# A change to a kernel

A Trainium2 kernel in raw Bass. Each change is traced through the code before it is run; then its result is given, and at the end why.

## The inputs

From the reference program:

~~~python
kernel_name = 'mk_prb_d1_jaxref_r8_b42707'
_drawn_inputs = setup_inputs
def setup_inputs(seed: int=0):
    np.random.seed(seed)
    _w = jnp.asarray
    def _L0_attn_setup():
        import jax, jax.numpy as jnp
        import numpy as np
        B, T, D, R = (4, 256, 128, 32)
        key = jax.random.key(seed)
        kx, ku = jax.random.split(key)
        x = jax.random.normal(kx, (B, T, D), dtype=jnp.float32)
        U = jax.random.normal(ku, (D, R), dtype=jnp.float32) * 0.05
        return {'x': x, 'U': U}
    _L0_attn_in = _L0_attn_setup()
    def _L0_ffn_setup():
        import jax, jax.numpy as jnp
        import numpy as np
        B, S, H = (4, 256, 128)
        E, K = (8, 2)
        I_R, I_S = (4 * H, 8 * H)
        CAP_FACTOR = 1.25
        SCALE = 1.0
        key = jax.random.key(seed)
        ks = jax.random.split(key, 9)
        std = 0.02
        return {'x': jax.random.normal(ks[0], (B, S, H), jnp.float32), 'router_w': std * jax.random.normal(ks[1], (E, H), jnp.float32), 'rg': std * jax.random.normal(ks[2], (E, H, I_R), jnp.float32), 'ru': std * jax.random.normal(ks[3], (E, H, I_R), jnp.float32), 'rd': std * jax.random.normal(ks[4], (E, I_R, H), jnp.float32), 'sg': std * jax.random.normal(ks[5], (H, I_S), jnp.float32), 'su': std * jax.random.normal(ks[6], (H, I_S), jnp.float32), 'sd': std * jax.random.normal(ks[7], (I_S, H), jnp.float32)}
    _L0_ffn_in = _L0_ffn_setup()
    _d = {'L0_attn_x': _L0_attn_in['x'], 'L0_attn_U': _L0_attn_in['U'], 'L0_ffn_router_w': _L0_ffn_in['router_w'], 'L0_ffn_rg': _L0_ffn_in['rg'], 'L0_ffn_ru': _L0_ffn_in['ru'], 'L0_ffn_rd': _L0_ffn_in['rd'], 'L0_ffn_sg': _L0_ffn_in['sg'], 'L0_ffn_su': _L0_ffn_in['su'], 'L0_ffn_sd': _L0_ffn_in['sd']}
    _x0 = _d['L0_attn_x']
    _d['L0_attn_x'] = jax.random.normal(jax.random.fold_in(jax.random.key(seed), 1), (4, 512, 128), dtype=_x0.dtype)
    del _x0
    return _d
def setup_inputs(seed=0):
    import zlib
    import numpy as np
    out = dict(_drawn_inputs(seed))
    spreads = {}
    factors = {'L0_attn_U': 8.0,
     'L0_ffn_router_w': 8.0,
     'L0_ffn_rg': 8.0,
     'L0_ffn_ru': 8.0,
     'L0_ffn_rd': 8.0,
     'L0_ffn_sg': 6.802,
     'L0_ffn_su': 6.762,
     'L0_ffn_sd': 6.765}
    for name, (base, spread) in spreads.items():
        noise = np.random.default_rng([zlib.crc32(name.encode()), seed]).standard_normal(out[name].shape)
        drawn = base * np.exp(spread * noise) if base else spread * noise
        out[name] = jnp.asarray(drawn.astype(out[name].dtype))
    for name, factor in factors.items():
        out[name] = (out[name] * factor).astype(out[name].dtype)
    return out
~~~

## The kernel

This version passes the check below. Parts that the changes do not touch are left out, as marked.

~~~python
from contextlib import ExitStack
import concourse.bass as bass
from concourse import mybir
ALU = mybir.AluOpType
ACT = mybir.ActivationFunctionType
AX_X = mybir.AxisListType.X
F32 = mybir.dt.float32
F32R = mybir.dt.float32r
BF16 = mybir.dt.bfloat16
I32 = mybir.dt.int32
P = 128
LN_EPS = 1e-5
RMS_EPS = 1.1920928955078125e-07
CAP_FACTOR = 1.25
TOP_K = 2
def moe_attention_kernel(nc, x_in, U_in, rw_in, rg_in, ru_in, rd_in, sg_in, su_in, sd_in, out):
    B, S, D = x_in.shape
    R = U_in.shape[1]
    E, _, IR = rg_in.shape
    IS = sg_in.shape[1]
    assert D == P and S == 512 and R == 32 and TOP_K == 2
    T = B * S
    NT = T // P
    TG = S // P
    CAP = max(int(CAP_FACTOR * T / E), 1)
    CR = IR // P
    CS = IS // P
    ZROW = E * CAP
    TAIL = CAP - 2 * P
    assert 0 < TAIL <= P and E <= 8
    EARLY = B - 1
    RW = D + 2
    XB = 5
    def block_job(b):
        return b if b < EARLY else b + E
    def block_chunk(b):
        return CS * b if b < EARLY else CS * b + CR * E
    def expert_job(e):
        return EARLY + e
    def expert_chunk(e):
        return CS * EARLY + CR * e
    slots_dram = nc.dram_tensor("slots_dram", (E * CAP, RW), F32).ap()
    routed_dram = nc.dram_tensor("routed_dram", (2 * T, D), F32).ap()
    x_v = x_in.rearrange("b (t p) d -> b p t d", p=P)
    out_v = out.rearrange("b (t p) d -> b p t d", p=P)
    routed_v = routed_dram.rearrange("(k b t p) d -> k b p t d", k=2, b=B, p=P)
    with ExitStack() as ctx:
        def sb(name, shape, dt=F32):
            return ctx.enter_context(nc.sbuf_tensor(name, shape, dt))
        def sem(name):
            return ctx.enter_context(nc.semaphore(name))
        acc = sb("acc", [P, NT, D])
# ... lines 53 to 73 left out
        rw_raw = sb("rw_raw", [E, D])
        rwT = sb("rwT", [P, 2 * E], F32R)
        U_raw = sb("U_raw", [P, R])
        U_hi = sb("U_hi", [P, 3, R], F32R)
        U_lo = sb("U_lo", [P, 3, R], F32R)
# ... lines 79 to 84 left out
        stats = sb("stats", [P, NT, 6])
        mv = sb("mv", [P, NT, 2])
        ve = sb("ve", [P, 2, NT])
# ... lines 88 to 91 left out
        rstd = sb("rstd", [P, 2, NT])
        nmr = sb("nmr", [P, NT])
        std = sb("std", [P, NT])
        rms = sb("rms", [P, NT])
        lg = sb("lg", [P, NT, 2 * E])
# ... lines 97 to 114 left out
        sw_raw = sb("sw_raw", [P, 2, IS])
        sw_hi = sb("sw_hi", [P, 2, IS], F32R)
# ... lines 117 to 132 left out
        bank = [ctx.enter_context(nc.psum_tensor(f"bank{i}", [P, 512], F32)) for i in range(8)]
# ... lines 134 to 138 left out
        rw_ps = bank[4][:, 64:64 + E]
        lg_ps = bank[5][:, 0:NT * 2 * E].rearrange("p (t c) -> p t c", t=NT)
# ... lines 141 to 143 left out
        x_in_s = [sem(f"x_loaded{g}") for g in range(B)]
        rw_loaded, U_loaded = sem("rw_loaded"), sem("U_loaded")
        sw_loaded = [sem(f"sw_loaded{h}") for h in range(2)]
# ... lines 147 to 164 left out
        ve_ready = sem("ve_ready")
        root_ready = sem("root_ready")
        rstd_ready, nmr_ready = sem("rstd_ready"), sem("nmr_ready")
        xn_ready = sem("xn_ready")
        xn_ready_act = sem("xn_ready_act")
        rwT_turned, rwT_hi_s, rwT_ready = sem("rwT_turned"), sem("rwT_hi_s"), sem("rwT_ready")
        U_hi_s, U_ready = sem("U_hi_s"), sem("U_ready")
        xnT_turned, xnT_hi_s, xnT_ready = sem("xnT_turned"), sem("xnT_hi_s"), sem("xnT_ready")
        lg_done, lg_copied = sem("lg_done"), sem("lg_copied")
# ... lines 174 to 182 left out
        sw_hi_s, sw_ready = sem("sw_hi_s"), sem("sw_ready")
# ... lines 184 to 191 left out
        def _(sp):
            def load_expert_weights(e, s):
                sp.dma_start(ew_raw[:, s, 0, :], rg_in[e]).then_inc(ew_loaded[s], 16)
                sp.dma_start(ew_raw[:, s, 1, :], ru_in[e]).then_inc(ew_loaded[s], 16)
            def load_down(e, s):
                sp.dma_start(rd[:, s, :, :], rd_in[e].rearrange("(c p) d -> p c d", p=P)
                             ).then_inc(rd_loaded[s], 16)
            def load_slots(e, s):
                rows = slots_dram[e * CAP:(e + 1) * CAP, :]
                sp.dma_start(xg[:, e % XB, 0:2, :], rows[0:2 * P, :].rearrange("(p r) d -> p r d", r=2)
                             ).then_inc(xg_loaded[s], 16)
                sp.dma_start(xg[0:TAIL, e % XB, 2, :], rows[2 * P:CAP, :]).then_inc(xg_loaded[s], 16)
            sp.dma_start(acc[:, 0:TG, :], x_v[0]).then_inc(x_in_s[0], 16)
            sp.dma_start(rw_raw[:, :], rw_in).then_inc(rw_loaded, 16)
            sp.dma_start(U_raw[:, :], U_in).then_inc(U_loaded, 16)
            for g in range(1, B):
                sp.dma_start(acc[:, TG * g:TG * g + TG, :], x_v[g]).then_inc(x_in_s[g], 16)
            for h in range(2):
                cols = slice(IS // 2 * h, IS // 2 * (h + 1))
                sp.dma_start(sw_raw[:, 0, cols], sg_in[:, cols]).then_inc(sw_loaded[h], 16)
                sp.dma_start(sw_raw[:, 1, cols], su_in[:, cols]).then_inc(sw_loaded[h], 16)
            sp.wait_ge(fill_set, 1)
            sp.wait_ge(fill_zeroed, 1)
            sp.dma_start(slots_dram.rearrange("(p a) d -> p a d", p=P),
                         fill[:, :].rearrange("p (o d) -> p o d", o=1).to_broadcast([P, E * CAP // P, RW])
                         ).then_inc(zero_filled, 16)
            sp.dma_start(sd[:, :, :], sd_in.rearrange("(c p) d -> p c d", p=P)).then_inc(sd_loaded, 16)
            sp.wait_ge(xn_ready, B)
            sp.wait_ge(xn_ready_act, B)
            sp.dma_start(row2[:, :, 2:RW], xn).then_inc(row2_copied, 16)
            for e in range(2):
# ... lines 223 to 247 left out
            for g in range(B - 1):
                sp.wait_ge(summed, g + 1)
                sp.dma_start(out_v[g], acc[:, TG * g:TG * g + TG, :]).then_inc(out_written, 16)
            sp.wait_ge(block_added, B)
            sp.dma_start(out_v[B - 1], acc[:, TG * (B - 1):NT, :]).then_inc(out_written, 16)
            sp.wait_ge(out_written, 16 * B)
        @block.gpsimd
        def _(pool):
            steps = [0]
            def after(ins):
                steps[0] += 1
                ins.then_inc(pool_step, 1)
                pool.wait_ge(pool_step, steps[0])
            G = nc.gpsimd
            G.iota(fill[:, 1:2].bitcast(I32), pattern=[[0, 1]], base=2 * T, channel_multiplier=0
# ... lines 263 to 271 left out
            G.iota(part_i[:, :], pattern=[[0, 1]], base=0, channel_multiplier=1)
            G.affine_select(out=seg[:, :].rearrange("p (e t) -> p e t", e=E),
                            in_=ones_f[:, 0:E * NT].rearrange("p (e t) -> p e t", e=E),
                            compare_op=ALU.is_gt, fill=0.0, base=0,
                            pattern=[[0, E], [1, NT]], channel_multiplier=0).then_inc(consts, 1)
            pool.wait_ge(consts, 1)
            after(G.memset(yL[3 * R:3 * R + 2, :].bitcast(F32), 1.0))
            G.iota(row1[:, :, 1].bitcast(I32), pattern=[[P, NT]], base=0, channel_multiplier=1)
            G.iota(row2[:, :, 1].bitcast(I32), pattern=[[P, NT]], base=T, channel_multiplier=1)
            pool.wait_ge(U_hi_s, 1)
            for j in range(3):
                last = G.tensor_tensor(U_lo[:, j, :], U_raw[:, :], U_hi[:, j, :].bitcast(F32), ALU.subtract)
            last.then_inc(U_ready, 1)
            for i in range(CS // 2):
                cols = slice(2 * P * i, 2 * P * (i + 1))
                pool.wait_ge(sw_hi_s, i + 1)
                G.tensor_tensor(sw_lo[:, :, cols], sw_raw[:, :, cols], sw_hi[:, :, cols].bitcast(F32),
                                ALU.subtract).then_inc(sw_ready, 1)
            pool.wait_ge(zero_filled, 16)
            pool.wait_ge(xn_ready, B)
            pool.wait_ge(xn_ready_act, B)
            pool.wait_ge(row2_copied, 16)
            pool.wait_ge(wgt_ready, 1)
            pool.wait_ge(slots_ready, 1)
            for t in range(NT):
                for k, row in enumerate((row1, row2)):
                    G.indirect_dma_start(
                        slots_dram, bass.IndirectOffsetOnAxis(slot_i[:, k, t:t + 1], 0), row[:, t, 0:RW], None,
                        bounds_check=E * CAP - 1, oob_is_err=False).then_inc(scattered, 16)
            def split_weights(e):
                pool.wait_ge(ew_hi_s, 2 * (e + 1))
                G.tensor_tensor(ew_lo[:, e % 2, :, :], ew_raw[:, e % 2, :, :],
                                ew_hi[:, e % 2, :, :].bitcast(F32), ALU.subtract).then_inc(ew_ready, 1)
            def write_routed(e):
                pool.wait_ge(eo_ready, e + 1)
                for r in range(3):
                    n = P if r < 2 else TAIL
                    G.indirect_dma_start(
                        routed_dram, bass.IndirectOffsetOnAxis(xg[0:n, e % XB, r, 1:2].bitcast(I32), 0),
                        eo[0:n, e % 2, r, :], None,
                        bounds_check=2 * T - 1, oob_is_err=False).then_inc(eo_written[e % 2], 16)
            split_weights(0)
            split_weights(1)
            pool.wait_ge(routed_zeroed, 16)
            for e in range(1, E):
                if e + 1 < E:
                    split_weights(e + 1)
                write_routed(e - 1)
            write_routed(E - 1)
        @block.scalar
        def _(act):
            C = nc.scalar
            def root_of(gs):
                ts = slice(TG * gs[0], TG * (gs[-1] + 1))
                act.wait_ge(ve_ready, gs[0] // 2 + 1)
                C.activation(root[:, :, ts], ve[:, :, ts], ACT.Sqrt, scale=0.25).then_inc(root_ready, 1)
            def normalize(g):
                act.wait_ge(nmr_ready, g // 2 + 1)
                for t in range(TG * g + TG // 2, TG * g + TG):
                    last = C.activation(xn[:, t, :], acc[:, t, :], ACT.Identity, bias=nmr[:, t:t + 1],
                                        scale=rstd[:, 0, t:t + 1])
                last.then_inc(xn_ready_act, 1)
            def turned_hi(g):
                act.wait_ge(xnT_turned, g + 1)
                C.copy(xnT_hi[:, S * g:S * g + S], turn_b[g % 2][:, :]).then_inc(xnT_hi_s, 1)
            def y_hi(g):
                cols = slice(S * g, S * g + S)
                act.wait_ge(y_done, g + 1)
                C.copy(yL[0:3 * R, cols], turn_b[g % 2][0:3 * R, :])
                C.copy(yR[0:3 * R, cols], turn_b[g % 2][0:3 * R, :]).then_inc(y_hi_s, 1)
                C.activation(ysq[:, cols], turn_b[g % 2][0:R, :], ACT.Square).then_inc(ysq_ready, 1)
            def n_hi(g):
                act.wait_ge(n_done, g + 1)
                if g > 0:
                    act.wait_ge(y_ready, g)
                C.copy(nhi[3 * R:3 * R + 2, :], turn_b[g % 2][3 * R:3 * R + 2, :]).then_inc(nhi_ready, 1)
            def exps(b):
                act.wait_ge(nb_done, b + 1)
                C.mul(nbias[:, TG * b:TG * b + TG], nb_ps[:, :, 0], 2.0).then_inc(nb_copied, 1)
                for j in range(TG):
                    t = TG * b + j
                    act.wait_ge(score_done, t + 1)
                    if j == 0:
                        act.wait_ge(nb_copied, b + 1)
                        if b >= 2:
                            act.wait_ge(att_done, 2 * (b - 1))
                    C.activation(probs[:, b % 2, j, :], bank[j][:, :], ACT.Exp,
                                 bias=nbias[:, t:t + 1], scale=2.0).then_inc(prob_ready, 1)
            def silu_chunk(q, n):
                act.wait_ge(chunk_done, q + 1)
                if q >= 2:
                    act.wait_ge(hid_ready, q - 1)
                C.activation(silu[:, q % 2, 0:n], gate_b[q % 2][:, 0:n], ACT.Silu).then_inc(silu_ready, 1)
            def round_weights(e, w):
                if w == 0:
                    act.wait_ge(ew_loaded[e % 2], 32 * (e // 2 + 1))
                    if e >= 2:
                        act.wait_ge(chunk_done, expert_chunk(e - 1))
                C.copy(ew_hi[:, e % 2, w, :], ew_raw[:, e % 2, w, :]).then_inc(ew_hi_s, 1)
            def slots_hi(e):
                act.wait_ge(xg_turned, e + 1)
                if e >= 2:
                    act.wait_ge(chunk_done, expert_chunk(e - 1))
                C.copy(xgT_hi[:, e % 2, :], turn_b[e % 2][:, 0:CAP]).then_inc(xg_hi_s, 1)
            def expert_out(e):
                act.wait_ge(job_done, expert_job(e) + 1)
                if e >= 2:
                    act.wait_ge(eo_written[e % 2], 48 * (e // 2))
                for r in range(3):
                    n = P if r < 2 else TAIL
                    last = C.activation(eo[0:n, e % 2, r, :], down_b[expert_job(e) % 2][0:n, D * r:D * r + D],
                                        ACT.Copy, scale=xg[0:n, e % XB, r, 0:1])
                last.then_inc(eo_ready, 1)
            act.wait_ge(U_loaded, 16)
            for j in range(3):
                last = C.copy(U_hi[:, j, :], U_raw[:, :])
            last.then_inc(U_hi_s, 1)
            act.wait_ge(rwT_turned, 1)
            C.copy(rwT[:, 0:E], rw_ps).then_inc(rwT_hi_s, 1)
            def round_shared(i):
                cols = slice(2 * P * i, 2 * P * (i + 1))
                act.wait_ge(sw_loaded[2 * i * P // (IS // 2)], 32)
                C.copy(sw_hi[:, :, cols], sw_raw[:, :, cols]).then_inc(sw_hi_s, 1)
            root_of((0, 1))
            normalize(0)
            normalize(1)
            turned_hi(0)
            round_shared(0)
            root_of((2, 3))
            turned_hi(1)
            normalize(2)
            normalize(3)
            round_shared(1)
            turned_hi(2)
            turned_hi(B - 1)
            for i in range(B - 2, CS // 2):
                round_shared(i)
                if i == B - 2:
                    act.wait_ge(lg_done, B)
                    C.copy(lg[:, :, :], lg_ps).then_inc(lg_copied, 1)
            for c in range(CS):
                silu_chunk(c, S)
                if c == 1:
                    y_hi(0)
                if c == 3:
                    y_hi(1)
                if c == 4:
                    n_hi(0)
            act.wait_ge(e2_asked, 1)
            C.activation(e2[:, :], m2[:, :], ACT.Exp).then_inc(e2_ready, 1)
            exps(0)
            n_hi(1)
            y_hi(2)
            n_hi(2)
            y_hi(3)
            exps(1)
# ... lines 428 to 432 left out
            for b in range(1, EARLY):
                for c in range(CS):
                    silu_chunk(block_chunk(b) + c, S)
            slots_hi(0)
            for e in range(E):
# ... lines 438 to 450 left out
        def _(dve):
            steps = [0]
            V = nc.vector
            def mark(ins):
                steps[0] += 1
                ins.then_inc(dve_step, 1)
            def settle():
                dve.wait_ge(dve_step, steps[0])
            def then(ins):
                mark(ins)
                settle()
            V.memset(fill[:, 0:1], 0.0)
            V.memset(fill[:, 2:RW], 0.0).then_inc(fill_zeroed, 1)
            V.memset(half[:, :], -0.5)
            V.memset(ones_bf[:, :], 1.0)
            V.memset(row1[:, :, RW:RW + 1], 1.0)
            dve.wait_ge(consts, 1)
            V.tensor_copy(e_ids[:, :], e_ids_i[:, :])
            then(V.tensor_scalar(row97[:, :], part_i[:, :], float(3 * R + 1), -1.0, ALU.is_equal, ALU.mult))
            then(V.tensor_copy(slot0[:, :, :], slot0_i[:, :, :]))
            V.tensor_scalar(slot_end[:, :, :], slot0[:, :, :], float(CAP), None, ALU.add
                            ).then_inc(dve_const, 1)
            def stats_of(gs):
                ts = slice(TG * gs[0], TG * (gs[-1] + 1))
                for g in gs:
                    dve.wait_ge(x_in_s[g], 16)
                    for t in range(TG * g, TG * g + TG):
                        last = V.bn_stats(stats[:, t, :], acc[:, t, :])
                then(last)
                for t in range(ts.start, ts.stop):
                    last = V.bn_aggr(mv[:, t, :], stats[:, t, :])
                then(last)
                V.tensor_scalar(ve[:, 0, ts], mv[:, ts, 1], LN_EPS, None, ALU.add)
                V.tensor_scalar(ve[:, 1, ts], mv[:, ts, 1], 1.0 + RMS_EPS, LN_EPS * RMS_EPS, ALU.mult, ALU.add
                                ).then_inc(ve_ready, 1)
            def rstd_of(gs):
                ts = slice(TG * gs[0], TG * (gs[-1] + 1))
                n = gs[0] // 2 + 1
                dve.wait_ge(root_ready, n)
                then(V.reciprocal(nw_a[:, :, ts], root[:, :, ts]))
                then(V.tensor_tensor(nw_b[:, :, ts], nw_a[:, :, ts], ve[:, :, ts], ALU.mult))
                then(V.scalar_tensor_tensor(out=nw_c[:, :, ts], in0=nw_b[:, :, ts], scalar=0.25,
                                            in1=root[:, :, ts], op0=ALU.mult, op1=ALU.add))
                V.reciprocal(rstd[:, :, ts], nw_c[:, :, ts]).then_inc(rstd_ready, 1)
                dve.wait_ge(rstd_ready, n)
                V.scalar_tensor_tensor(out=nmr[:, ts], in0=mv[:, ts, 0], scalar=-1.0, in1=rstd[:, 0, ts],
                                       op0=ALU.mult, op1=ALU.mult).then_inc(nmr_ready, 1)
            def normalize(g):
                for t in range(TG * g, TG * g + TG // 2):
                    last = V.tensor_scalar(xn[:, t, :], acc[:, t, :], mv[:, t, 0:1], rstd[:, 0, t:t + 1],
                                           ALU.subtract, ALU.mult)
                last.then_inc(xn_ready, 1)
            def turned_lo(g):
                cols = slice(S * g, S * g + S)
                dve.wait_ge(xnT_hi_s, g + 1)
                V.tensor_tensor(xnT_lo[:, cols], turn_b[g % 2][:, :], xnT_hi[:, cols].bitcast(F32),
                                ALU.subtract).then_inc(xnT_ready, 1)
            stats_of((0, 1))
            rstd_of((0, 1))
            normalize(0)
            normalize(1)
            dve.wait_ge(rwT_hi_s, 1)
            V.tensor_tensor(rwT[:, E:2 * E], rw_ps, rwT[:, 0:E].bitcast(F32), ALU.subtract
                            ).then_inc(rwT_ready, 1)
            stats_of((2, 3))
            turned_lo(0)
            rstd_of((2, 3))
            normalize(2)
            normalize(3)
            turned_lo(1)
            dve.wait_ge(rstd_ready, B // 2)
            mark(V.tensor_tensor(std[:, :], ve[:, 0, :], rstd[:, 0, :], ALU.mult))
            turned_lo(2)
            settle()
            mark(V.tensor_tensor(rms[:, :], std[:, :], rstd[:, 1, :], ALU.mult))
            turned_lo(3)
            settle()
            def per_token(ap):
                return ap.rearrange("p (t o) -> p t o", o=1).to_broadcast([P, NT, E])
            ids = e_ids[:, :].rearrange("p (o e) -> p o e", o=1).to_broadcast([P, NT, E])
            def route_logits():
                dve.wait_ge(lg_copied, 1)
                then(V.tensor_tensor(z2[:, :, :], lg[:, :, 0:E], lg[:, :, E:2 * E], ALU.add))
                then(V.tensor_tensor(z[:, :, :], z2[:, :, :], per_token(rms[:, :]), ALU.mult))
                mark(V.tensor_reduce(m1[:, :], z[:, :, :], AX_X, ALU.max))
            def route_best():
                settle()
                then(V.tensor_tensor(z2[:, :, :], z[:, :, :], per_token(m1[:, :]), ALU.subtract))
                then(V.tensor_scalar(z[:, :, :], z2[:, :, :], -87.5, None, ALU.max))
                mark(V.tensor_scalar(z2[:, :, :], z[:, :, :], 0.0, float(E), ALU.is_lt, ALU.mult))
            def route_first():
                settle()
                then(V.tensor_tensor(key[:, :, :], z2[:, :, :], ids, ALU.add))
                then(V.tensor_reduce(i1[:, :], key[:, :, :], AX_X, ALU.min))
                mark(V.tensor_tensor(chosen[:, 0, :, :], ids, per_token(i1[:, :]), ALU.is_equal))
            def route_next():
                settle()
                then(V.scalar_tensor_tensor(out=z2[:, :, :], in0=chosen[:, 0, :, :], scalar=-1000.0, in1=z[:, :, :],
                                            op0=ALU.mult, op1=ALU.add))
                V.tensor_reduce(m2[:, :], z2[:, :, :], AX_X, ALU.max).then_inc(e2_asked, 1)
                dve.wait_ge(e2_asked, 1)
                mark(V.tensor_tensor(key[:, :, :], z2[:, :, :], per_token(m2[:, :]), ALU.is_lt))
            def route_second():
                settle()
                then(V.scalar_tensor_tensor(out=z2[:, :, :], in0=key[:, :, :], scalar=float(E), in1=ids,
                                            op0=ALU.mult, op1=ALU.add))
                mark(V.tensor_reduce(i2[:, :], z2[:, :, :], AX_X, ALU.min))
            def route_chosen():
                settle()
                then(V.tensor_tensor(chosen[:, 1, :, :], ids, per_token(i2[:, :]), ALU.is_equal))
                V.tensor_tensor(sel[:, :, :].rearrange("p e t -> p t e"), chosen[:, 0, :, :], chosen[:, 1, :, :], ALU.add
                                ).then_inc(sel_ready, 1)
            def route_slots():
                flat = lambda a: a.rearrange("p e t -> p (e t)")
                dve.wait_ge(rank_done, 1)
                then(V.tensor_tensor_scan(flat(incl[:, :, :]), seg[:, :], tot_ps, 0.0, ALU.mult, ALU.add))
                V.tensor_tensor(pos[:, :, :], incl[:, :, :], rank_ps, ALU.add).then_inc(pos_ready, 1)
                dve.wait_ge(pos_ready, 1)
                then(V.tensor_tensor(over[:, :, :], pos[:, :, :], slot_end[:, :, :], ALU.is_ge))
                then(V.scalar_tensor_tensor(out=flat(slot[:, :, :]), in0=flat(over[:, :, :]),
                                            scalar=float(2 * ZROW), in1=flat(pos[:, :, :]),
                                            op0=ALU.mult, op1=ALU.add))
                for k in range(2):
                    last = V.tensor_tensor(pick[:, k, :, :], chosen[:, k, :, :],
                                           slot[:, :, :].rearrange("p e t -> p t e"), ALU.mult)
                then(last)
                then(V.tensor_reduce(slot_f[:, :, :], pick[:, :, :, :], AX_X, ALU.add))
                V.tensor_scalar(slot_i[:, :, :], slot_f[:, :, :], float(ZROW), None, ALU.min
                                ).then_inc(slots_ready, 1)
            def route_weights():
                dve.wait_ge(e2_ready, 1)
                then(V.tensor_scalar(e2p[:, :], e2[:, :], 1.0, None, ALU.add))
                then(V.reciprocal(row1[:, :, 0], e2p[:, :]))
                V.tensor_tensor(row2[:, :, 0], row1[:, :, 0], e2[:, :], ALU.mult).then_inc(wgt_ready, 1)
            def y_lo(g):
                cols = slice(S * g, S * g + S)
                ps = turn_b[g % 2]
                dve.wait_ge(y_hi_s, g + 1)
                V.tensor_tensor(yR[R:2 * R, cols], ps[R:2 * R, :], yL[R:2 * R, cols].bitcast(F32),
                                ALU.subtract)
                V.tensor_tensor(yL[2 * R:3 * R, cols], ps[2 * R:3 * R, :],
                                yR[2 * R:3 * R, cols].bitcast(F32), ALU.subtract)
            def n_lo(g):
                cols = slice(S * g, S * g + S)
                dve.wait_ge(nhi_ready, g + 1)
                V.scalar_tensor_tensor(out=yR[3 * R:3 * R + 2, cols], in0=nhi[3 * R:3 * R + 2, :].bitcast(F32),
                                       scalar=row97[3 * R:3 * R + 2, 0:1],
                                       in1=turn_b[g % 2][3 * R:3 * R + 2, :],
                                       op0=ALU.mult, op1=ALU.add).then_inc(y_ready, 1)
            def add_attention(b, h):
                dve.wait_ge(att_done, 2 * b + h + 1)
                o = down_b[h][:, 0:2 * (D + 1)].rearrange("p (r c) -> p r c", r=2)
                t = TG * b + 2 * h
                then(V.reciprocal(rden[:, t:t + 2], o[:, :, D]))
                for r in range(2):
                    last = V.scalar_tensor_tensor(out=acc[:, t + r, :], in0=o[:, r, 0:D],
                                                  scalar=rden[:, t + r:t + r + 1], in1=acc[:, t + r, :],
                                                  op0=ALU.mult, op1=ALU.add)
                last.then_inc(att_added, 1)
            def mult_chunk(q, n, hid):
                dve.wait_ge(silu_ready, q + 1)
                V.tensor_tensor(hid, up_b[q % 2][:, 0:n], silu[:, q % 2, 0:n], ALU.mult).then_inc(hid_ready, 1)
            def slots_lo(e):
                dve.wait_ge(xg_hi_s, e + 1)
                V.tensor_tensor(xgT_lo[:, e % 2, :], turn_b[e % 2][:, 0:CAP],
                                xgT_hi[:, e % 2, :].bitcast(F32), ALU.subtract).then_inc(xg_ready, 1)
            def block_sum(b):
                dve.wait_ge(job_done, block_job(b) + 1)
                if b == B - 1:
                    dve.wait_ge(summed, B)
                elif b > 0:
                    dve.wait_ge(att_added, 2 * (b + 1))
                a = acc[:, TG * b:TG * b + TG, :].rearrange("p t d -> p (t d)")
                V.tensor_tensor(a, down_b[block_job(b) % 2][:, :], a, ALU.add).then_inc(block_added, 1)
            def mult_of_block(b, c):
                if b >= 2 and c == 0:
                    dve.wait_ge(job_done, block_job(b - 2) + 1)
                mult_chunk(block_chunk(b) + c, S, hid_s[:, b % 2, c, :])
            def add_routed(g):
                if g < B - 1:
                    dve.wait_ge(block_added, g + 1)
                dve.wait_ge(routed_loaded[g], 32)
                ts = slice(TG * g, TG * g + TG)
                then(V.tensor_tensor(acc[:, ts, :], routed[0][:, ts, :], acc[:, ts, :], ALU.add))
                V.tensor_tensor(acc[:, ts, :], routed[1][:, ts, :], acc[:, ts, :], ALU.add
                                ).then_inc(summed, 1)
            route_logits()
            mult_of_block(0, 0)
            route_best()
            mult_of_block(0, 1)
            route_first()
            mult_of_block(0, 2)
            route_next()
            mult_of_block(0, 3)
            route_second()
            route_chosen()
            mult_of_block(0, 4)
            y_lo(0)
            mult_of_block(0, 5)
            n_lo(0)
            mult_of_block(0, 6)
            mult_of_block(0, 7)
            route_slots()
            route_weights()
            y_lo(1)
            n_lo(1)
            y_lo(2)
            block_sum(0)
            dve.wait_ge(block_added, 1)
            n_lo(2)
            y_lo(3)
            add_attention(0, 0)
            n_lo(3)
# ... lines 664 to 667 left out
            for b in range(1, EARLY):
                for c in range(CS):
                    mult_of_block(b, c)
                if b >= 2:
                    block_sum(b - 1)
            slots_lo(0)
            for e in range(E):
                if e + 1 < E:
                    slots_lo(e + 1)
                if e >= 2:
                    dve.wait_ge(job_done, expert_job(e - 2) + 1)
                for c in range(CR):
                    mult_chunk(expert_chunk(e) + c, CAP, hid_e[:, e % 2, c, :])
# ... lines 681 to 688 left out
        def _(pe):
            M = nc.tensor.matmul
            def parts(o, w_hi, w_lo, m_hi, m_lo):
                M(o, w_hi, m_hi, start=True, stop=False)
                M(o, w_hi, m_lo, start=False, stop=False)
                return M(o, w_lo, m_hi, start=False, stop=True)
            def turn(g):
                pe.wait_ge(xn_ready, g + 1)
                pe.wait_ge(xn_ready_act, g + 1)
                if g >= 2:
                    pe.wait_ge(xnT_ready, g - 1)
                for j in range(TG):
                    last = nc.tensor.transpose(turn_b[g % 2][:, P * j:P * j + P], xn[:, TG * g + j, :],
                                               ident[:, :])
                last.then_inc(xnT_turned, 1)
            def logits(g):
                pe.wait_ge(xnT_ready, g + 1)
                for t in range(TG * g, TG * g + TG):
                    M(lg_ps[:, t, :], xnT_hi[:, P * t:P * t + P], rwT[:, :], start=True, stop=False)
                    last = M(lg_ps[:, t, :], xnT_lo[:, P * t:P * t + P], rwT[:, :], start=False, stop=True)
                last.then_inc(lg_done, 1)
            def project(g):
                cols = slice(S * g, S * g + S)
                if g < 2:
                    pe.wait_ge(xnT_ready, B + g - 1)
                else:
                    pe.wait_ge(y_ready, g - 1)
                parts(turn_b[g % 2][0:3 * R, :], U_hi[:, :, :].rearrange("p j r -> p (j r)"),
                      U_lo[:, :, :].rearrange("p j r -> p (j r)"), xnT_hi[:, cols], xnT_lo[:, cols]
                      ).then_inc(y_done, 1)
            def norms(g):
                pe.wait_ge(ysq_ready, g + 1)
                M(turn_b[g % 2][3 * R:3 * R + 2, :], half[:, :], ysq[:, S * g:S * g + S], start=True, stop=True
                  ).then_inc(n_done, 1)
            def score(b, j):
                if b == 0:
                    pe.wait_ge(hid_ready, CS - 1 + j // 2)
                else:
                    pe.wait_ge(prob_ready, TG * (b - 1) + j + 1)
                if j == TG - 1:
                    pe.wait_ge(nb_copied, b + 1)
                M(bank[j][:, :], yL[0:3 * R + 2, S * b + P * j:S * b + P * j + P],
                  yR[0:3 * R + 2, S * b:S * b + S], start=True, stop=True).then_inc(score_done, 1)
            def first_scores(b):
                pe.wait_ge(y_ready, b + 1)
                for j in range(TG - 1):
                    score(b, j)
                if b == 0:
                    pe.wait_ge(hid_ready, CS)
                else:
                    pe.wait_ge(prob_ready, TG * b)
                for j in range(TG):
                    t = TG * b + j
                    last = M(nb_ps[:, j, :], ysq[:, P * t:P * t + P], half[:, :], start=True, stop=True)
                last.then_inc(nb_done, 1)
# ... lines 744 to 757 left out
            def ranks():
                pe.wait_ge(sel_ready, 1)
                s = sel[:, :, :].rearrange("p e t -> p (e t)")
                M(bank[5][:, rank_cols], tri[:, :], s, start=True, stop=False)
                M(bank[5][:, rank_cols], ones_f[0:1, :], slot0[0:1, :, :].rearrange("p e t -> p (e t)"),
                  start=False, stop=True)
                M(tot_ps, ones_bf[:, :], s, start=True, stop=True).then_inc(rank_done, 1)
            def up_chunk(q, n, w_hi, w_lo, m_hi, m_lo):
                if q >= 2:
                    pe.wait_ge(silu_ready, q - 1)
                parts(gate_b[q % 2][:, 0:n], w_hi(0), w_lo(0), m_hi, m_lo)
                if q >= 2:
                    pe.wait_ge(hid_ready, q - 1)
                parts(up_b[q % 2][:, 0:n], w_hi(1), w_lo(1), m_hi, m_lo).then_inc(chunk_done, 1)
            def up_block(b, cs=range(CS)):
                for c in cs:
                    if b == 0:
                        pe.wait_ge(sw_ready, c // 2 + 1)
                    up_chunk(block_chunk(b) + c, S, lambda w: sw_hi[:, w, P * c:P * c + P],
                             lambda w: sw_lo[:, w, P * c:P * c + P],
                             xnT_hi[:, S * b:S * b + S], xnT_lo[:, S * b:S * b + S])
            def bank_free(job):
                if job == 0:
                    pe.wait_ge(rwT_ready, 1)
                elif job <= 2:
                    pe.wait_ge(att_added, 2 * B)
                elif job - 2 < EARLY:
                    pe.wait_ge(block_added, job - 1)
                else:
                    pe.wait_ge(eo_ready, job - 1 - EARLY)
            def down_block(b):
                job = block_job(b)
                bank_free(job)
                if b == 0:
                    pe.wait_ge(sd_loaded, 16)
                pe.wait_ge(hid_ready, block_chunk(b) + CS)
                for i in range(TG):
                    for c in range(CS):
                        last = M(down_b[job % 2][:, D * i:D * i + D], hid_s[:, b % 2, c, P * i:P * i + P],
                                 sd[:, c, :], start=(c == 0), stop=(c == CS - 1))
                last.then_inc(job_done, 1)
            def turn_slots(e):
                s = e % 2
                pe.wait_ge(xg_loaded[s], 32 * (e // 2 + 1))
                if e >= 2:
                    pe.wait_ge(xg_ready, e - 1)
                for r in range(3):
                    n = P if r < 2 else TAIL
                    last = nc.tensor.transpose(turn_b[s][:, P * r:P * r + n], xg[0:n, e % XB, r, 2:RW],
                                               ident[0:n, 0:n])
                last.then_inc(xg_turned, 1)
            def up_expert(e):
                s = e % 2
                pe.wait_ge(ew_ready, e + 1)
                pe.wait_ge(xg_ready, e + 1)
                for c in range(CR):
                    up_chunk(expert_chunk(e) + c, CAP, lambda w: ew_hi[:, s, w, P * c:P * c + P],
                             lambda w: ew_lo[:, s, w, P * c:P * c + P], xgT_hi[:, s, :], xgT_lo[:, s, :])
            def down_expert(e):
                job = expert_job(e)
                bank_free(job)
                pe.wait_ge(rd_loaded[e % 3], 16 * (e // 3 + 1))
                pe.wait_ge(hid_ready, expert_chunk(e) + CR)
                for r in range(3):
                    n = P if r < 2 else TAIL
                    for c in range(CR):
                        last = M(down_b[job % 2][0:n, D * r:D * r + D], hid_e[:, e % 2, c, P * r:P * r + n],
                                 rd[:, e % 3, c, :], start=(c == 0), stop=(c == CR - 1))
                last.then_inc(job_done, 1)
            pe.wait_ge(consts, 1)
            pe.wait_ge(rw_loaded, 16)
            nc.tensor.transpose(rw_ps, rw_raw[:, :], ident[0:E, 0:E]).then_inc(rwT_turned, 1)
            turn(0)
            turn(1)
            pe.wait_ge(rwT_ready, 1)
            logits(0)
            logits(1)
            turn(2)
            turn(3)
            logits(2)
            logits(3)
            up_block(0, range(0, 2))
            pe.wait_ge(U_ready, 1)
            pe.wait_ge(dve_const, 1)
            project(0)
            up_block(0, range(2, 4))
            project(1)
            norms(0)
            up_block(0, range(4, 6))
            norms(1)
            up_block(0, range(6, CS))
            ranks()
            first_scores(0)
            project(2)
            score(0, TG - 1)
            down_block(0)
            norms(2)
            project(3)
            for b in range(B):
                if b + 1 < B:
# ... lines 858 to 864 left out
            for b in range(1, EARLY):
                up_block(b)
                if b >= 2:
                    down_block(b - 1)
# ... lines 869 to 881 left out
_INS = ['L0_attn_x', 'L0_attn_U', 'L0_ffn_router_w', 'L0_ffn_rg', 'L0_ffn_ru', 'L0_ffn_rd',
        'L0_ffn_sg', 'L0_ffn_su', 'L0_ffn_sd']
_OUTS = [((4, 512, 128), 'float32')]
def kernel(**inputs):
# ... lines 886 to 891 left out
    for name in _INS:
        a = _np.ascontiguousarray(inputs[name])
        arrays[f"in_{name}_dram"] = a
        args.append(nc.dram_tensor(f"in_{name}_dram", a.shape, _mybir.dt.from_np(a.dtype), kind="ExternalInput").ap())
    for i, (shape, dtype) in enumerate(_OUTS):
        dt = _mybir.dt.from_np(_np.dtype(dtype))
        args.append(nc.dram_tensor(f"out_{i}_dram", shape, dt, kind="ExternalOutput").ap())
# ... lines 899 to 903 left out
~~~

## The check

Each version is built for the chip and then run in the instruction-level simulator with its race detector on. The run must end, and the outputs must be finite and agree with the reference within bounds. A version can fail by a data race, a semaphore race, a deadlock, NaN or inf, wrong values, a read of memory that it has not written, or a refusal by the build. The simulator fills memory that was never written with NaN and refuses most reads of bytes that still belong to an earlier tile.

## Change 1, to the kernel above

~~~diff
--- before.py
+++ after.py
@@ -28,6 +28,9 @@
     ZROW = E * CAP
     TAIL = CAP - 2 * P
     assert 0 < TAIL <= P and E <= 8
+    PASSES = [(0,), (1,), (2, 3)]
+    pass_of = [i for i, gs in enumerate(PASSES) for _ in gs]
+    assert len(pass_of) == B
     EARLY = B - 1
     RW = D + 2
     XB = 5
@@ -201,15 +204,20 @@
                 sp.dma_start(xg[:, e % XB, 0:2, :], rows[0:2 * P, :].rearrange("(p r) d -> p r d", r=2)
                              ).then_inc(xg_loaded[s], 16)
                 sp.dma_start(xg[0:TAIL, e % XB, 2, :], rows[2 * P:CAP, :]).then_inc(xg_loaded[s], 16)
-            sp.dma_start(acc[:, 0:TG, :], x_v[0]).then_inc(x_in_s[0], 16)
-            sp.dma_start(rw_raw[:, :], rw_in).then_inc(rw_loaded, 16)
-            sp.dma_start(U_raw[:, :], U_in).then_inc(U_loaded, 16)
-            for g in range(1, B):
+            def load_x(g):
                 sp.dma_start(acc[:, TG * g:TG * g + TG, :], x_v[g]).then_inc(x_in_s[g], 16)
-            for h in range(2):
+            def load_shared(h):
                 cols = slice(IS // 2 * h, IS // 2 * (h + 1))
                 sp.dma_start(sw_raw[:, 0, cols], sg_in[:, cols]).then_inc(sw_loaded[h], 16)
                 sp.dma_start(sw_raw[:, 1, cols], su_in[:, cols]).then_inc(sw_loaded[h], 16)
+            load_x(0)
+            load_x(1)
+            load_shared(0)
+            for g in range(2, B):
+                load_x(g)
+            sp.dma_start(rw_raw[:, :], rw_in).then_inc(rw_loaded, 16)
+            sp.dma_start(U_raw[:, :], U_in).then_inc(U_loaded, 16)
+            load_shared(1)
             sp.wait_ge(fill_set, 1)
             sp.wait_ge(fill_zeroed, 1)
             sp.dma_start(slots_dram.rearrange("(p a) d -> p a d", p=P),
@@ -323,10 +331,10 @@
             C = nc.scalar
             def root_of(gs):
                 ts = slice(TG * gs[0], TG * (gs[-1] + 1))
-                act.wait_ge(ve_ready, gs[0] // 2 + 1)
+                act.wait_ge(ve_ready, pass_of[gs[0]] + 1)
                 C.activation(root[:, :, ts], ve[:, :, ts], ACT.Sqrt, scale=0.25).then_inc(root_ready, 1)
             def normalize(g):
-                act.wait_ge(nmr_ready, g // 2 + 1)
+                act.wait_ge(nmr_ready, pass_of[g] + 1)
                 for t in range(TG * g + TG // 2, TG * g + TG):
                     last = C.activation(xn[:, t, :], acc[:, t, :], ACT.Identity, bias=nmr[:, t:t + 1],
                                         scale=rstd[:, 0, t:t + 1])
@@ -382,40 +390,44 @@
                     last = C.activation(eo[0:n, e % 2, r, :], down_b[expert_job(e) % 2][0:n, D * r:D * r + D],
                                         ACT.Copy, scale=xg[0:n, e % XB, r, 0:1])
                 last.then_inc(eo_ready, 1)
+            def round_shared(i):
+                cols = slice(2 * P * i, 2 * P * (i + 1))
+                act.wait_ge(sw_loaded[2 * i * P // (IS // 2)], 32)
+                C.copy(sw_hi[:, :, cols], sw_raw[:, :, cols]).then_inc(sw_hi_s, 1)
+            root_of(PASSES[0])
+            round_shared(0)
+            normalize(0)
+            root_of(PASSES[1])
+            turned_hi(0)
+            normalize(1)
+            root_of(PASSES[2])
+            turned_hi(1)
+            round_shared(1)
+            normalize(2)
+            normalize(3)
+            silu_chunk(0, S)
+            turned_hi(2)
             act.wait_ge(U_loaded, 16)
             for j in range(3):
                 last = C.copy(U_hi[:, j, :], U_raw[:, :])
             last.then_inc(U_hi_s, 1)
             act.wait_ge(rwT_turned, 1)
             C.copy(rwT[:, 0:E], rw_ps).then_inc(rwT_hi_s, 1)
-            def round_shared(i):
-                cols = slice(2 * P * i, 2 * P * (i + 1))
-                act.wait_ge(sw_loaded[2 * i * P // (IS // 2)], 32)
-                C.copy(sw_hi[:, :, cols], sw_raw[:, :, cols]).then_inc(sw_hi_s, 1)
-            root_of((0, 1))
-            normalize(0)
-            normalize(1)
-            turned_hi(0)
-            round_shared(0)
-            root_of((2, 3))
-            turned_hi(1)
-            normalize(2)
-            normalize(3)
-            round_shared(1)
-            turned_hi(2)
-            turned_hi(B - 1)
-            for i in range(B - 2, CS // 2):
-                round_shared(i)
-                if i == B - 2:
-                    act.wait_ge(lg_done, B)
-                    C.copy(lg[:, :, :], lg_ps).then_inc(lg_copied, 1)
-            for c in range(CS):
+            silu_chunk(1, S)
+            turned_hi(3)
+            round_shared(2)
+            silu_chunk(2, S)
+            round_shared(3)
+            silu_chunk(3, S)
+            act.wait_ge(lg_done, B)
+            C.copy(lg[:, :, :], lg_ps).then_inc(lg_copied, 1)
+            for c in range(4, CS):
                 silu_chunk(c, S)
-                if c == 1:
+                if c == 4:
                     y_hi(0)
-                if c == 3:
+                if c == 5:
                     y_hi(1)
-                if c == 4:
+                if c == 6:
                     n_hi(0)
             act.wait_ge(e2_asked, 1)
             C.activation(e2[:, :], m2[:, :], ACT.Exp).then_inc(e2_ready, 1)
@@ -470,13 +482,14 @@
             then(V.tensor_copy(slot0[:, :, :], slot0_i[:, :, :]))
             V.tensor_scalar(slot_end[:, :, :], slot0[:, :, :], float(CAP), None, ALU.add
                             ).then_inc(dve_const, 1)
-            def stats_of(gs):
+            def stats_of(g):
+                dve.wait_ge(x_in_s[g], 16)
+                for t in range(TG * g, TG * g + TG):
+                    last = V.bn_stats(stats[:, t, :], acc[:, t, :])
+                mark(last)
+            def variances_of(gs):
+                settle()
                 ts = slice(TG * gs[0], TG * (gs[-1] + 1))
-                for g in gs:
-                    dve.wait_ge(x_in_s[g], 16)
-                    for t in range(TG * g, TG * g + TG):
-                        last = V.bn_stats(stats[:, t, :], acc[:, t, :])
-                then(last)
                 for t in range(ts.start, ts.stop):
                     last = V.bn_aggr(mv[:, t, :], stats[:, t, :])
                 then(last)
@@ -485,7 +498,7 @@
                                 ).then_inc(ve_ready, 1)
             def rstd_of(gs):
                 ts = slice(TG * gs[0], TG * (gs[-1] + 1))
-                n = gs[0] // 2 + 1
+                n = pass_of[gs[0]] + 1
                 dve.wait_ge(root_ready, n)
                 then(V.reciprocal(nw_a[:, :, ts], root[:, :, ts]))
                 then(V.tensor_tensor(nw_b[:, :, ts], nw_a[:, :, ts], ve[:, :, ts], ALU.mult))
@@ -505,26 +518,6 @@
                 dve.wait_ge(xnT_hi_s, g + 1)
                 V.tensor_tensor(xnT_lo[:, cols], turn_b[g % 2][:, :], xnT_hi[:, cols].bitcast(F32),
                                 ALU.subtract).then_inc(xnT_ready, 1)
-            stats_of((0, 1))
-            rstd_of((0, 1))
-            normalize(0)
-            normalize(1)
-            dve.wait_ge(rwT_hi_s, 1)
-            V.tensor_tensor(rwT[:, E:2 * E], rw_ps, rwT[:, 0:E].bitcast(F32), ALU.subtract
-                            ).then_inc(rwT_ready, 1)
-            stats_of((2, 3))
-            turned_lo(0)
-            rstd_of((2, 3))
-            normalize(2)
-            normalize(3)
-            turned_lo(1)
-            dve.wait_ge(rstd_ready, B // 2)
-            mark(V.tensor_tensor(std[:, :], ve[:, 0, :], rstd[:, 0, :], ALU.mult))
-            turned_lo(2)
-            settle()
-            mark(V.tensor_tensor(rms[:, :], std[:, :], rstd[:, 1, :], ALU.mult))
-            turned_lo(3)
-            settle()
             def per_token(ap):
                 return ap.rearrange("p (t o) -> p t o", o=1).to_broadcast([P, NT, E])
             ids = e_ids[:, :].rearrange("p (o e) -> p o e", o=1).to_broadcast([P, NT, E])
@@ -634,21 +627,47 @@
                 then(V.tensor_tensor(acc[:, ts, :], routed[0][:, ts, :], acc[:, ts, :], ALU.add))
                 V.tensor_tensor(acc[:, ts, :], routed[1][:, ts, :], acc[:, ts, :], ALU.add
                                 ).then_inc(summed, 1)
+            stats_of(0)
+            variances_of(PASSES[0])
+            stats_of(1)
+            rstd_of(PASSES[0])
+            normalize(0)
+            variances_of(PASSES[1])
+            stats_of(2)
+            rstd_of(PASSES[1])
+            turned_lo(0)
+            normalize(1)
+            stats_of(3)
+            variances_of(PASSES[2])
+            turned_lo(1)
+            rstd_of(PASSES[2])
+            normalize(2)
+            normalize(3)
+            mult_of_block(0, 0)
+            turned_lo(2)
+            dve.wait_ge(rwT_hi_s, 1)
+            V.tensor_tensor(rwT[:, E:2 * E], rw_ps, rwT[:, 0:E].bitcast(F32), ALU.subtract
+                            ).then_inc(rwT_ready, 1)
+            dve.wait_ge(rstd_ready, len(PASSES))
+            mark(V.tensor_tensor(std[:, :], ve[:, 0, :], rstd[:, 0, :], ALU.mult))
+            mult_of_block(0, 1)
+            settle()
+            mark(V.tensor_tensor(rms[:, :], std[:, :], rstd[:, 1, :], ALU.mult))
+            turned_lo(3)
+            mult_of_block(0, 2)
+            mult_of_block(0, 3)
+            settle()
             route_logits()
-            mult_of_block(0, 0)
             route_best()
-            mult_of_block(0, 1)
+            mult_of_block(0, 4)
             route_first()
-            mult_of_block(0, 2)
             route_next()
-            mult_of_block(0, 3)
+            y_lo(0)
+            mult_of_block(0, 5)
             route_second()
             route_chosen()
-            mult_of_block(0, 4)
-            y_lo(0)
-            mult_of_block(0, 5)
+            mult_of_block(0, 6)
             n_lo(0)
-            mult_of_block(0, 6)
             mult_of_block(0, 7)
             route_slots()
             route_weights()
@@ -770,6 +789,7 @@
                     pe.wait_ge(hid_ready, q - 1)
                 parts(up_b[q % 2][:, 0:n], w_hi(1), w_lo(1), m_hi, m_lo).then_inc(chunk_done, 1)
             def up_block(b, cs=range(CS)):
+                pe.wait_ge(xnT_ready, b + 1)
                 for c in cs:
                     if b == 0:
                         pe.wait_ge(sw_ready, c // 2 + 1)
@@ -828,24 +848,24 @@
             pe.wait_ge(rw_loaded, 16)
             nc.tensor.transpose(rw_ps, rw_raw[:, :], ident[0:E, 0:E]).then_inc(rwT_turned, 1)
             turn(0)
+            up_block(0, range(0, 1))
             turn(1)
-            pe.wait_ge(rwT_ready, 1)
-            logits(0)
-            logits(1)
+            up_block(0, range(1, 2))
             turn(2)
             turn(3)
-            logits(2)
-            logits(3)
-            up_block(0, range(0, 2))
+            up_block(0, range(2, 3))
+            pe.wait_ge(rwT_ready, 1)
+            for g in range(B):
+                logits(g)
             pe.wait_ge(U_ready, 1)
             pe.wait_ge(dve_const, 1)
+            up_block(0, range(3, 4))
             project(0)
-            up_block(0, range(2, 4))
             project(1)
+            up_block(0, range(4, 6))
             norms(0)
-            up_block(0, range(4, 6))
+            up_block(0, range(6, CS))
             norms(1)
-            up_block(0, range(6, CS))
             ranks()
             first_scores(0)
             project(2)
~~~

### Trace

1. The diff, in its order.
 - Constants: `PASSES` and `pass_of` = [0,1,2,2].
 - Sync queue: x groups 0 and 1, then shared half 0, x groups 2 and 3, router and U loads, then shared half 1. Semaphores `x_in_s`, `sw_loaded`, `rw_loaded`, `U_loaded`.
 - ACT: `root_of` and `normalize` thresholds now come from `pass_of`.
 - ACT order: `round_shared` moves first, `silu_chunk(0, S)` comes before the U and `rwT` copies, and `y_hi`, `n_hi` move to c == 4, 5, 6. Touches `U_hi_s`, `rwT_hi_s`, `chunk_done`, `xnT_turned`, `lg_copied`.
 - DVE: `stats_of` is split into a `mark` part and `variances_of`. `rstd_of` has a new n. The body is moved after the helper definitions and `mult_of_block(0, 0..3)` moves up.
 - PE: `up_block` waits `xnT_ready`. Chunks 0, 1 and 2 move between the turns. Logits come after chunk 2, chunk 3 after the U waits, and `norms` are later.

2. Pass counts. `variances_of` increments `ve_ready` once per pass, so it goes 1, 2, 3. ACT waits `pass_of[gs[0]] + 1`, which is 1, 2, 3. `root_ready`, `rstd_ready` and `nmr_ready` each rise once per pass, and group 3 waits `nmr_ready` >= 3. The waits `len(PASSES)` and n agree with these counts. The thresholds close.

3. Does the split `stats_of` leave a same-engine read of `stats` unordered? `mark(last)` counts the last bn_stats, and `variances_of` opens with `settle()`, which waits `dve_step` to reach all marked steps. `stats_of(1)` is marked before `rstd_of(PASSES[0])`, and `variances_of(PASSES[1])` settles again before its bn_aggr. For pass 2, `stats_of(2)` and `stats_of(3)` both precede its settle. The Trainium skill on VectorE says a semaphore is what makes such a read safe, and here the semaphore stands.

4. Loads. `load_x(g)` covers g = 0..3 once each and `load_shared(h)` covers h = 0, 1 with 32 per `sw_loaded`. `round_shared(0)` and `(1)` use `sw_loaded[0]` (2·i·128 // 512 = 0 for i = 0, 1), and i = 2, 3 use index 1. The Sync queue has no wait before these loads, so all are issued. The PE wait `rw_loaded` >= 16 is met.

5. ACT's first stretch. `root_of(PASSES[0])` needs `ve_ready` 1, supplied by DVE from x group 0. `round_shared(0)` then raises `sw_hi_s` to 1. `normalize(0)` needs `nmr_ready` 1 from `rstd_of(PASSES[0])`, and DVE reaches it after `stats_of(1)`. `root_of(PASSES[1])` needs `ve_ready` 2, from the `variances_of(PASSES[1])` that follows DVE's `normalize(0)`. `turned_hi(0)` needs `xnT_turned` 1 from PE `turn(0)`, which needs `xn_ready` 1 and `xn_ready_act` 1. All of these arrive.

6. PE after `turn(0)`. `up_block(0, range(0, 1))` waits `xnT_ready` >= 1, which DVE `turned_lo(0)` gives after `rstd_of(PASSES[1])`. It then executes `pe.wait_ge(sw_ready, c // 2 + 1)` with c = 0, so `sw_ready` >= 1. Who raises `sw_ready`? Only Pool does in the printed code:
 `G.tensor_tensor(sw_lo[:, :, cols], ...).then_inc(sw_ready, 1)`.

7. Pool's order is not in the diff. After the iotas it reads `pool.wait_ge(U_hi_s, 1)`, then the three `U_lo` subtractions, and only then the loop over `sw_hi_s`. Could the shared split start before U? No: the wait on `U_hi_s` stands in front of it on the same queue. So `sw_ready` 1 needs `U_hi_s` 1, although `sw_hi_s` is already 1.

8. Who raises `U_hi_s`, and when? ACT does, by `last.then_inc(U_hi_s, 1)` after `act.wait_ge(U_loaded, 16)`. In the old body this was ACT's first work. In the new body it stands after `normalize(3)`, `silu_chunk(0, S)` and `turned_hi(2)`. `silu_chunk(0, S)` opens with `act.wait_ge(chunk_done, q + 1)`, so `chunk_done` >= 1. That count comes from `up_chunk` alone, on its second `parts(...)`, and the first such call is PE chunk 0 of step 6.

9. Does ACT even get as far as `silu_chunk(0, S)`? Before it come `normalize(1)`, `root_of(PASSES[2])`, `turned_hi(1)`, `round_shared(1)` and `normalize(2)`. `turned_hi(1)` waits `xnT_turned` >= 2, which is PE `turn(1)`. On PE, `turn(1)` follows chunk 0. So ACT stops already at `turned_hi(1)`, one place earlier than step 8 supposed, and the U copies are still further down. The cycle is:
 - PE at chunk 0 waits `sw_ready` 1 (it holds 0).
 - Pool waits `U_hi_s` 1 (it holds 0).
 - ACT at `turned_hi(1)` waits `xnT_turned` 2 (it holds 1).
 - PE would supply 2 only after chunk 0.
 The second blocker, `silu_chunk(0, S)`, closes the same cycle through `chunk_done`.

10. Can another increment break it? `U_hi_s` has one printed producer, `sw_ready` one, and `xnT_turned` one per `turn`. Left-out ranges hold other code, but nothing printed points to a second producer there. DVE halts as a consequence: after `stats_of(3)` and `variances_of(PASSES[2])`, `turned_lo(1)` waits `xnT_hi_s` 2. No timing enters: each queue meets its wait in program order.

11. The remaining places, briefly.
 - Router copies: `rw_ps` in bank 4 is read later by ACT and DVE. The first `down_block` has `bank_free(0)` waiting `rwT_ready`, which keeps bank 4 safe if `down_b[0]` is that bank; its definition is left out.
 - `lg_ps` in bank 5 is copied by ACT after `lg_done` >= 4, before `ranks()`, which hangs on `sel_ready` through `lg_copied`.
 - `up_chunk` for q = 2 waits `silu_ready` 1 and `hid_ready` 1; `mult_of_block(0, 0)` on DVE precedes `turned_lo(2)`, which would be in order without the cycle.
 - `norms(0)` waits `ysq_ready` 1, and `project(0)` waits `xnT_ready` >= 3, below the 4 already required by logits.
 - `mult_of_block` is now called after its definition, since the DVE body was moved below all helpers.

12. Does any earlier fault come first? Up to the halt, DVE runs steps 2 and 3 with their waits, ACT's writes to `xn` halves are disjoint from DVE's, and PE has written only `rw_ps` and `turn_b[0]`. `turn_b[0]` is read by ACT after `xnT_turned` 1 and by DVE after `xnT_hi_s` 1, so no unordered access is visible before the halt. The forecast is that PE, Pool and ACT will wait on each other at chunk 0 on every schedule, a deadlock.

Verdict before the run: it deadlocks (chance of passing: 2 in 100).

### Result

The version deadlocked.

~~~text
DeadlockException: Deadlock detected!
simulate(): machine quiescent with 48 timeline(s) still parked — deadlock:
  core 0 I-1201: parked on SemWait { wait: SyncWait { sync_type: semaphore, id: 170, ant_name: Some("sw_ready"), wait_mode: sem_ge_imm, wait_value: Some(1), wait_reg: None }, receive_overhead_ns: 29 }
  core 0 I-168: parked on SemWait { wait: SyncWait { sync_type: semaphore, id: 144, ant_name: Some("U_hi_s"), wait_mode: sem_ge_imm, wait_value: Some(1), wait_reg: None }, receive_overhead_ns: 35 }
[cut]
~~~

## Trying a fix

Steps 6 to 9 found it: I-1201 is parked on `sw_ready` 1, I-168 on `U_hi_s` 1; the message is cut thereafter. Pool must split shared pairs 0 and 1 before waiting for U, matching ACT's new order and keeping the late U load.

~~~diff
--- before.py
+++ after.py
@@ -287,13 +287,17 @@
             G.iota(row1[:, :, 1].bitcast(I32), pattern=[[P, NT]], base=0, channel_multiplier=1)
             G.iota(row2[:, :, 1].bitcast(I32), pattern=[[P, NT]], base=T, channel_multiplier=1)
+            def split_shared(i):
+                cols = slice(2 * P * i, 2 * P * (i + 1))
+                pool.wait_ge(sw_hi_s, i + 1)
+                G.tensor_tensor(sw_lo[:, :, cols], sw_raw[:, :, cols], sw_hi[:, :, cols].bitcast(F32),
+                                ALU.subtract).then_inc(sw_ready, 1)
+            for i in range(2):
+                split_shared(i)
             pool.wait_ge(U_hi_s, 1)
             for j in range(3):
                 last = G.tensor_tensor(U_lo[:, j, :], U_raw[:, :], U_hi[:, j, :].bitcast(F32), ALU.subtract)
             last.then_inc(U_ready, 1)
-            for i in range(CS // 2):
-                cols = slice(2 * P * i, 2 * P * (i + 1))
-                pool.wait_ge(sw_hi_s, i + 1)
-                G.tensor_tensor(sw_lo[:, :, cols], sw_raw[:, :, cols], sw_hi[:, :, cols].bitcast(F32),
-                                ALU.subtract).then_inc(sw_ready, 1)
+            for i in range(2, CS // 2):
+                split_shared(i)
             pool.wait_ge(zero_filled, 16)
             pool.wait_ge(xn_ready, B)
~~~

Pool now raises `sw_ready` to 1 from `round_shared(0)`, so chunk 0 and `turn(1)` proceed; `round_shared(1)` gives 2 for chunk 2, before the U copies. U_ready then precedes chunk 3, and pairs 2 and 3 precede chunk 4. Counts stay at four. The remaining risk is a second fault hidden in the moved chunks, most likely a race in a left-out buffer or bank; the printed waits show none. Chance of passing: 86 in 100.

The patched version passed the check.

The run confirms the cure: the version ends and passes, though it was not run on a chip. The change keeps its load and queue order; only Pool's U split is later. The forecast's "pairs 2 and 3 precede chunk 4" is false: chunk 4 waits for `sw_ready` 3, so pair 2; pair 3 is first needed by chunk 6. Its "must" is too strong for pair 1: chunk 2 is the first to need that pair, and ACT's U copies wait for nothing from chunk 2, so pair 0 alone ahead of the wait for U would break this cycle (untested). Moving ACT's U copies before `turned_hi(1)` would also break the cycle, untested.

## Why change 1 failed

The rule comes from the code: each queue takes its waits in program order, so an increment is held back by every wait in front of it. Before the change, ACT copied `U_hi` as its first work, with no wait in front but the one for the U load, so Pool's order was safe. A chip would hang too (not run): the Trainium skill on debugging hangs lists unsatisfiable semaphore waits as a cause.

The trace in hindsight. Step 7 decided it, with the cycle of step 9, and both hold. Only step 9's "one place earlier" is miscounted: its list leaves out `normalize(3)`, and `turned_hi(1)` stands four calls ahead of `silu_chunk(0, S)`. Step 1 misplaces one chunk: the diff puts chunk 2, `up_block(0, range(2, 3))`, after `turn(3)`, not between the turns; nothing in the forecast rests on it. Its "`round_shared` moves first" fits the definition only: ACT's first call is `root_of(PASSES[0])`, as step 5 has it. The `pass_of` thresholds 1, 2, 3 of step 2 hold on recount. Step 10's remark on further producers leaned on left-out lines; the parked waits agree with it. Step 11's bank 4 point stays conditional on the left-out definition of `down_b`. The trace named no second fault, and the patched version met none in the check.

To carry over. When work is reordered so that a consumer starts earlier or a producer later, walk the unchanged order of the queues between them too: any wait standing ahead of the needed increment must be met without the consumer's later work.
